# Transformer layer: causal ALiBi attention, then a top-two LoRA-expert projection

A Trainium2 kernel in raw Bass, and a series of changes to it. Each change is traced through the code, then its result is given.

The kernel normalises and projects four chunks of 512 tokens, then walks sixteen steps of one late and one early attention unit of four heads, and ends with the output projection and the expert layer. In a step the tensor engine mixes maximum slots, score tiles and value tiles in the order of `pe_order`; the vector engine reduces the slots into `negm`, the scalar engine takes exponentials into `probs`, and the pool splits the maxima into three bfloat16 parts and masks diagonal tiles. Slots rotate through three PSUM banks, and each one adds one to `slot_free` when the vector engine is done with it. A "turn" slot transposes the split maxima, which the vector engine copies to `m_t` and the sync engine writes to `m_dram`. All ordering between engines is by hand-counted semaphores, with per-trip offsets from `at_loop` inside the loops.

## The inputs

The reference program's inputs, by name, type and shape:

~~~text
L0_attn_hidden_states: float32 [2, 1024, 512]
L0_attn_Wqkv: float32 [512, 544]
L0_attn_Wo: float32 [512, 512]
L0_ffn_W_base: float32 [512, 512]
L0_ffn_b_base: float32 [512]
L0_ffn_W_gate: float32 [8, 512]
L0_ffn_A: float32 [8, 16, 512]
L0_ffn_B: float32 [8, 512, 16]
~~~

## The kernel

This version passes the check below. Parts that the changes do not touch are left out, as marked.

~~~python
from contextlib import ExitStack
import concourse.bass as bass
from concourse import mybir
F32 = mybir.dt.float32
BF16 = mybir.dt.bfloat16
U32 = mybir.dt.uint32
ALU = mybir.AluOpType
ACT = mybir.ActivationFunctionType
AX_X = mybir.AxisListType.X
P = 128
B, S, D = 2, 1024, 512
H, DH = 32, 16
E, R = 8, 16
KC = D // P
CH = 512
QT = CH // P
NCH = B * S // CH
UH = 4
PAIRS = H // UH // 2
NB = 2 * PAIRS
NK = B * NB
NU = 2 * NK
PARTS = ((0, 0), (0, 1), (0, 2), (1, 0), (1, 1), (2, 0))
ROW_ALIBI = len(PARTS) * DH
N_ALIBI = 10
ROW_MAX = ROW_ALIBI + N_ALIBI
ROWS = ROW_MAX + 3
N_STAIR = P // DH - 1
STAIR_ROWS = ROWS + N_STAIR
QSCALE = DH ** -0.5
EPS = 1e-5
VW = 32
TURN_AFTER = 3
LAG = 2
XW = E * R + E
NT = B * S // P
LINKS_PER_TILE = 16
class Chain:
    def __init__(self, eng, sem):
        self.eng, self.sem, self.n, self.i, self.per = eng, sem, 0, None, 0
    def link(self, ins, plain_next=False):
        ins.then_inc(self.sem, 1)
        self.n += 1
        self.eng.wait_ge(self.sem, self.n if self.i is None else self.n + self.i * self.per)
        if plain_next:
            self.eng.nop(nofuse=True)
    def enter(self, i, per):
        self.i, self.per, self.first = i, per, self.n
    def leave(self, times):
        assert self.n - self.first == self.per
        self.n, self.i = self.first + times * self.per, None
def unit(k, late):
    return 2 * k + 1 - late
def max_slots(late):
    full = [[("full", late, t, (j,)) for j in range(UH)] for t in range(QT)]
    diag = [[("diag", late, t, tuple(range(j, j + per))) for j in range(0, UH, per)] for t, per in enumerate((2, 2, 1, 1))]
    if not late:
        return sum(diag, [])
    return full[0] + full[1] + diag[0] + full[2] + diag[1] + full[3] + diag[2] + diag[3]
LATE_SLOTS, EARLY_SLOTS = len(max_slots(1)), len(max_slots(0))
FIRST_SLOTS = max_slots(0) + max_slots(1) + [("turn", 1, None, None)]
SLOTS = max_slots(1) + max_slots(0)
SLOTS.insert(LATE_SLOTS + TURN_AFTER, ("turn", 1, None, None))
SLOTS.insert(TURN_AFTER, ("turn", 0, None, None))
NSL = len(SLOTS)
NSB = 3
LATE_END = LATE_SLOTS + 1
assert len(FIRST_SLOTS) == NSL - 1
def slots_of(k):
    return FIRST_SLOTS if k == 0 else SLOTS if k < NK else [("turn", 0, None, None)]
def slot_index(k, r):
    return r if k == 0 else NSL * k - 1 + r
def reduced(u):
    k, late = u // 2, 1 - u % 2
    if k == 0:
        return EARLY_SLOTS + late * LATE_SLOTS
    return slot_index(k, LATE_END if late else NSL)
def turned_by(u):
    k, late = u // 2, 1 - u % 2
    if late:
        return slot_index(k, slots_of(k).index(("turn", 1, None, None)) + 1)
    return slot_index(k + 1, slots_of(k + 1).index(("turn", 0, None, None)) + 1)
TILES = [(1, t, max(0, P * (t - QT))) for t in range(2 * QT)] + [(0, t, P * t) for t in range(QT)]
NTI = len(TILES)
DIAGS = 2 * QT
HALVES = [2 if CH - off > 256 else 1 for _, _, off in TILES]
SC0 = [sum(HALVES[:n]) for n in range(NTI + 1)]
NSC = SC0[NTI]
def pe_order(k):
    work = []
    for n, (late, t, off) in enumerate(TILES):
        w = CH - off
        if 1 <= k <= NK:
            work.append((UH // HALVES[n] * w, ("scores", k - 1, (n, 0))))
        m, v = (k - 1, n - LAG) if n >= LAG else (k - 2, n - LAG + NTI)
        if 0 <= m < NK:
            work.append((UH * (CH - TILES[v][2]), ("values", m, v)))
        if 1 <= k <= NK and HALVES[n] == 2:
            work.append((UH // 2 * w, ("scores", k - 1, (n, 1))))
        if k == NK + 1 and n == LAG - 1:
            break
    slots = [("slot", k, r) for r in range(len(slots_of(k)))] if k <= NK else []
    cost = [slot_time(slots_of(k)[r]) for _, _, r in slots]
    total = sum(w for w, _ in work)
    out, done, put = [], 0, 0
    for w, piece in work:
        while put < len(slots) and sum(cost[:put + 1]) <= SLOTS_AHEAD * cost[0] + sum(cost) * done / total:
            out.append(slots[put])
            put += 1
        done += w
        out.append(piece)
    return out + slots[put:]
def slot_time(slot):
    kind, _, t, js = slot
    return P if kind == "turn" else CH if kind == "full" else len(js) * (P * (t + 1) + CH // 8)
OUT_AMONG = [(1, 1), (2, 1), (3, 1), (4, 1), (7, 0), (9, 0), (10, 0), (11, 0)]
TURN_AT = 9
def first_slots():
    out, r = {}, 0
    for (c, m), n in FIRST_COUNTS.items():
        out[c, m] = range(r, r + n)
        r += n
    assert r == len(FIRST_SLOTS)
    return out
FIRST_COUNTS = {(2, 0): 4, (2, 1): 4, (2, 2): 4, (2, 3): 4, (2, 4): 6, (3, 0): 7, (3, 1): 6, (3, 2): 5, (3, 3): 1}
RING = [(c, m) if m != "v" else (c - 1, 5) for c in range(NCH) for m in ([0, "v", 1, 2, 3, 4] if c else range(5))] + [(NCH - 1, 5)]
SLOTS_AHEAD = 1.0
assert NSC % 2 == 0 and NSL % NSB == 0 and NTI % 4 == 0
def build(nc, x, wqkv, wo, wb, ag, lora, bias, ident_in, identb_in, future_in, kmask_in, kalibi_in, qalibi_in, stair_in, iota_in, out):
    with ExitStack() as ctx:
        def sb(name, shape, dt=F32):
            return ctx.enter_context(nc.sbuf_tensor(name, shape, dt))
        def sem(name):
            return ctx.enter_context(nc.semaphore(name))
        q_dram = nc.dram_tensor("q_dram", (NCH, 3, D, CH), BF16, kind="Internal").ap()
        m_dram = nc.dram_tensor("m_dram", (NU, 3, UH * QT, P), BF16, kind="Internal").ap()
        o_dram = nc.dram_tensor("o_dram", (NU, P, CH), F32, kind="Internal").ap()
        sum_dram = nc.dram_tensor("sum_dram", (NU, UH, CH), F32, kind="Internal").ap()
        rcp_dram = nc.dram_tensor("rcp_dram", (NU, UH, CH), F32, kind="Internal").ap()
        AR = PAIRS * CH
# ... lines 141 to 143 left out
        def heads_of(c):
            return arena[:, c * 2 * AR:c * 2 * AR + AR].rearrange("p (g q) -> p g q", g=PAIRS)
        def rcps_of(c):
            return arena[:, c * 2 * AR + AR:(c + 1) * 2 * AR].rearrange("p (g q) -> p g q", g=PAIRS)
        work = sb("work", [P, 4 * UH * CH])
        probs = work[:, :].rearrange("p (r j q) -> p r j q", r=4, j=UH)
# ... lines 150 to 153 left out
        def x2_of(c):
            at = k_tmp[:, 0:QT * D] if c == 0 else work[:, (c - 1) * QT * D:c * QT * D]
            return at.rearrange("p (n d) -> p n d", d=D)
        x_sb = sb("x_sb", [P, 2, QT, D])
        k_op = sb("k_op", [P, B, S], BF16)
# ... lines 159 to 178 left out
        newt = sb("newt", [P, QT])
        negm = sb("negm", [P, 2, 2, UH * QT])
        m_part = sb("m_part", [P, 2, 3, UH * QT], BF16)
        m_rest = sb("m_rest", [P, UH * QT])
# ... lines 183 to 195 left out
        psum = ctx.enter_context(nc.psum_tensor("psum", [P, 8, 512], F32))
# ... lines 197 to 207 left out
        turned = sem("turned")
        xnT_ready = sem("xnT_ready")
        proj_full = sem("proj_full")
        proj_free = sem("proj_free")
        q_hi_ready = sem("q_hi_ready")
        q_split = sem("q_split")
        q_stored = sem("q_stored")
        vt_full = sem("vt_full")
        v_ready = sem("v_ready")
        k_ready = sem("k_ready")
        dve_chain = sem("dve_chain")
        q_loaded = sem("q_loaded")
        slot_full = sem("slot_full")
        slot_free = sem("slot_free")
        pool_chain = sem("pool_chain")
        m_split = sem("m_split")
        m_stored = sem("m_stored")
        m_loaded = sem("m_loaded")
        s_full = sem("s_full")
        exp_done = sem("exp_done")
        diag_done = sem("diag_done")
        pv_done = sem("pv_done")
        o_copied = sem("o_copied")
        o_stored = sem("o_stored")
        sums_in = sem("sums_in")
        rcp_ready = sem("rcp_ready")
        rcp_stored = sem("rcp_stored")
        heads_in = [sem(f"heads_in{c}") for c in range(NCH)]
        x2_in = [sem(f"x2_in{c}") for c in range(NCH)]
        att_ready = sem("att_ready")
        y_full = sem("y_full")
# ... lines 239 to 258 left out
        N_W, N_C, N_W2 = 5, 8, 5
        def at_loop(base, i, per):
            return base if i is None else base + i * per
        def unit_col(u, j, i):
            g, s = (u % (2 * NB)) // 4, (u // 2) % 2
            return at_loop((((PAIRS * (1 - u % 2) + g) * 2 + s) * UH + j) * CH, i, 2 * UH * CH)
        @block.sync
        def _(sp):
# ... lines 267 to 282 left out
            def load_queries(c):
                sp.wait_ge(q_loaded, 16 * 6 * c)
                sp.wait_ge(q_stored, 16 * 4 * (c + 1))
                for n, (a, _) in enumerate(PARTS):
                    sp.dma_start(q_op_pairs[DH * n:DH * (n + 1), c % 2].rearrange("d g (h q) -> d (g h) q", q=CH),
                                 q_dram[c, a].rearrange("(h d) q -> d h q", d=DH)).then_inc(q_loaded, 16)
            def load_pair(g, i=None):
                sp.wait_ge(q_loaded, at_loop(16 * 12 * (1 + g), i, 16 * 12))
                plain_next()
                sp.wait_ge(s_full, at_loop(NSC * 2 * (g + 1), i, 2 * NSC))
                plain_next()
                gi = at_loop(g, i, 1)
                for late in range(2):
                    for n, (a, _) in enumerate(PARTS):
                        sp.dma_start(q_op_pairs[DH * n:DH * (n + 1), late, bass.ds(gi, 1)].rearrange("d g (h q) -> d (g h) q", q=CH),
                                     q_dram[NCH // 2 + late, a, bass.ds(gi * P, P)].rearrange("(h d) q -> d h q", d=DH)
                                     ).then_inc(q_loaded, 16)
            def plain_next():
                sp.nop(nofuse=True)
            def store_unit(u, i=None):
                uu = at_loop(u, i, 4)
                sp.wait_ge(o_copied, at_loop(u + 1, i, 4))
                plain_next()
                if u:
                    sp.wait_ge(o_stored, at_loop(32 * u, i, 128))
                    plain_next()
                sp.dma_start(o_dram[bass.ds(uu, 1)].rearrange("u p q -> (u p) q"), o_sb[:, u % 2]).then_inc(o_stored, 16)
                ones = DH * (1 - (u // 2) % 2)
                sp.dma_start(sum_dram[bass.ds(uu, 1)].rearrange("u j q -> (u j) q"),
                             o_sb[ones:P:VW, u % 2]).then_inc(o_stored, 16)
            def max_rows(u, i=None):
                uu = at_loop(u, i, 4)
                sp.wait_ge(slot_free, at_loop(turned_by(u), i, 2 * NSL))
                plain_next()
                sp.dma_start(m_dram[bass.ds(uu, 1)].rearrange("u a n q -> (u a n) q"), m_t[:, u % 2]).then_inc(m_stored, 16)
# ... lines 318 to 324 left out
            def load_sums(b):
                sp.wait_ge(o_stored, 32 * 2 * NB * (b + 1))
                if b:
                    sp.wait_ge(rcp_stored, 16 * b)
                sp.dma_start(sums[:], sum_dram[2 * NB * b:2 * NB * (b + 1)].rearrange("u j (s q) -> (u j s) q", s=2)
                             ).then_inc(sums_in, 16)
            def store_rcps(b):
                sp.wait_ge(rcp_ready, b + 1)
                sp.dma_start(rcp_dram[2 * NB * b:2 * NB * (b + 1)].rearrange("u j (s q) -> (u j s) q", s=2), sums[:]
                             ).then_inc(rcp_stored, 16)
# ... lines 335 to 346 left out
            def step(k, i=None):
                if k >= 2:
                    store_unit(2 * k - 3, i)
                if 1 <= k <= NK:
                    max_rows(2 * k - 1, i)
                if k < NK:
                    max_rows(2 * k, i)
                if 1 <= k <= NK:
                    store_unit(2 * k - 2, i)
            load_queries(0)
# ... lines 357 to 380 left out
            with sp.Fori(0, PAIRS - 2) as i:
                step(NB + 4, i)
                step(NB + 5, i)
            step(NK)
            step(NK + 1)
            sp.wait_ge(pv_done, NTI * NK)
            load_sums(1)
            sp.dma_start(x2_of(1), x_rows[1]).then_inc(x2_in[1], 16)
# ... lines 389 to 400 left out
        def _(pe):
            def transposes(c, tiles=range(QT)):
                for t in tiles:
                    n = QT * c + t
                    pe.wait_ge(xn_ready, n + 1)
                    if n >= 2:
                        pe.wait_ge(xnT_ready, n - 1)
                    for k in range(KC):
                        last = nc.tensor.transpose(psum[:, NSB + n % 2, k * P:(k + 1) * P],
                                                   x_sb[:, c % 2, t, k * P:(k + 1) * P], ident[:])
                    last.then_inc(turned, 1)
            def ring_bank(c, m):
                n = RING.index((c, m))
                if n >= 3:
                    old_c, old_m = RING[n - 3]
                    if old_m < 5:
                        pe.wait_ge(proj_free, 5 * old_c + old_m + 1)
                    else:
                        pe.wait_ge(v_ready, old_c + 1)
                return psum[:, 5 + n % 3]
# ... lines 421 to 432 left out
            def values(c):
                bank = ring_bank(c, 5)
                pe.wait_ge(proj_free, 5 * c + 5)
                for t in range(QT):
                    last = nc.tensor.transpose(bank[:, 112 * t:112 * (t + 1)], kv[:, t * P:(t + 1) * P], ident[0:112, 0:112])
                last.then_inc(vt_full, 1)
            def max_slot(k, r, i):
                kind, late, t, js = slots_of(k)[r]
                idx, per = slot_index(k, r), 2 * NSL
                if idx >= NSB:
                    pe.wait_ge(slot_free, at_loop(idx - NSB + 1, i, per))
                bank = psum[:, idx % NSB]
                if kind == "turn":
# ... lines 446 to 462 left out
            def scores(m, at, i):
# ... lines 464 to 470 left out
                if idx >= 2:
                    pe.wait_ge(exp_done, at_loop(idx - 1, i, 2 * NSC))
                for a in range(heads):
                    col = unit_col(unit(m, late), heads * hp + a, i) + off
# ... lines 475 to 499 left out
            def step(k, i=None):
                for what, m, n in pe_order(k):
                    if k == 1 and what == "scores" and n == (0, 1):
                        values(NCH - 1)
                    if k == NK and what == "scores" and n in OUT_AMONG:
                        tile, g = divmod(OUT_AMONG.index(n), PAIRS)
                        out_proj(tile, None, (g,))
                    if k == NK and what == "scores" and n == (TURN_AT, 0):
                        turn_xn2(0, None)
                    {"slot": max_slot, "scores": scores, "values": values_product}[what](m, n, i)
            def out_proj(n, i, some=range(PAIRS)):
                if n == 0 and 0 in some:
                    pe.wait_ge(slot_free, NSL * NK - 1)
                pe.wait_ge(att_ready, at_loop(n + 1, i, 2))
                if n >= 2:
                    pe.wait_ge(x1_ready, at_loop(n - 1, i, 2))
                for g in some:
                    last = nc.tensor.matmul(psum[:, n % 2], att[:, n % 2, g, :], wo_sb[:, g, :], start=(g == 0), stop=(g == PAIRS - 1))
                if g == PAIRS - 1:
                    last.then_inc(y_full, 1)
            def turn_xn2(n, i):
                pe.wait_ge(xn2_ready, at_loop(n + 1, i, 2))
                if n >= 2:
                    pe.wait_ge(xn2T_ready, at_loop(n - 1, i, 2))
                for k in range(KC):
                    last = nc.tensor.transpose(psum[:, 2 + n % 2, k * P:(k + 1) * P], xn2[:, n % 2, k * P:(k + 1) * P], ident[:])
                last.then_inc(turned2, 1)
            def base_and_lora_in(n, i):
                pe.wait_ge(xn2T_ready, at_loop(n + 1, i, 2))
                if n >= 1:
                    pe.wait_ge(hw_ready, at_loop(n, i, 2))
                for k in range(KC):
                    last = nc.tensor.matmul(psum[:, 4, 0:XW], xn2T[:, n % 2, k, :], ag_sb[:, k, :], start=(k == 0), stop=(k == KC - 1))
                last.then_inc(h_full, 1)
                if n >= 2:
                    pe.wait_ge(y_ready, at_loop(n - 1, i, 2))
                for k in range(KC):
                    nc.tensor.matmul(psum[:, 6 + n % 2], xn2T[:, n % 2, k, :], wb_sb[:, k, :], start=(k == 0), stop=False)
            def turn_hw(n, i):
                pe.wait_ge(hw_ready, at_loop(n + 1, i, 2))
                if n >= 1:
                    pe.wait_ge(hwT_ready, at_loop(n, i, 2))
                nc.tensor.transpose(psum[:, 5, 0:P], hw[:, n % 2], ident[:]).then_inc(hw_turned, 1)
            def lora_out(n, i):
                pe.wait_ge(hwT_ready, at_loop(n + 1, i, 2))
                nc.tensor.matmul(psum[:, 6 + n % 2], hwT[:, n % 2], lora_sb[:], start=False, stop=True).then_inc(z_full, 1)
# ... lines 546 to 594 left out
        def _(act):
            def rstd_first(c):
                act.wait_ge(var_ready, c + 1)
                nc.scalar.activation(lnv[:], ve[:], ACT.Ln).then_inc(ln_done, 1)
                act.wait_ge(ln_done, c + 1)
                nc.scalar.activation(rstd[:], lnv[:], ACT.Exp, scale=-0.5).then_inc(rstd_guess, 1)
            def xnT_copies(c, tiles=range(QT)):
                for t in tiles:
                    n = QT * c + t
                    act.wait_ge(turned, n + 1)
                    if t == 0 and c >= 2:
                        act.wait_ge(proj_full, 5 * (c - 1))
                    nc.scalar.copy(xnT[:, c % 2, :, t * P:(t + 1) * P],
                                   psum[:, NSB + n % 2].rearrange("p (k q) -> p k q", k=KC)).then_inc(xnT_ready, 1)
            def query_hi(c, m):
                n = 4 * c + m
                act.wait_ge(proj_full, 5 * c + m + 1)
                if n >= 2:
                    act.wait_ge(q_split, n - 1)
                if n >= 4:
                    act.wait_ge(q_stored, 16 * (n - 3))
                nc.scalar.mul(q4[:, n % 2], psum[:, 5 + RING.index((c, m)) % 3], QSCALE).then_inc(proj_free, 1)
                act.wait_ge(proj_free, 5 * c + m + 1)
                nc.scalar.copy(qpart[:, n % 4, 0], q4[:, n % 2]).then_inc(q_hi_ready, 1)
            def keys_values(c):
                act.wait_ge(proj_full, 5 * c + 5)
                if c:
                    act.wait_ge(k_ready, c)
                    act.wait_ge(vt_full, c)
                nc.scalar.copy(kv[:], psum[0:112, 5 + RING.index((c, 4)) % 3]).then_inc(proj_free, 1)
            act.dma_start(ident[:], ident_in).then_inc(ident_in_sem, 16)
            act.dma_start(kmask[:], kmask_in).then_inc(w_in, 16)
# ... lines 627 to 630 left out
            for c in range(NCH):
                for m in range(4):
                    query_hi(c, m)
                    if m == 1 and c + 2 < NCH:
                        rstd_first(c + 2)
                    if m in (1, 2) and c + 1 < NCH:
                        xnT_copies(c + 1, (2 * m - 2, 2 * m - 1))
                keys_values(c)
            def exps(m, n, i):
                w = CH - TILES[n][2]
                if NTI * m + n == 2:
                    act.wait_ge(q_stored, 16 * 4 * NCH)
# ... lines 643 to 645 left out
                for hp in range(HALVES[n]):
                    idx = NSC * m + SC0[n] + hp
                    act.wait_ge(s_full, at_loop(idx + 1, i, 2 * NSC))
                    b0 = NSB + 2 * (idx % 2)
                    if heads == 2:
                        src = psum[:, b0:b0 + 2, 0:w]
                    else:
                        src = psum[:, b0:b0 + 2].rearrange("p b q -> p (b q)")[:, 0:UH * w].rearrange("p (j q) -> p j q", j=UH)
                    nc.scalar.activation(probs[:, n % 4, heads * hp:heads * (hp + 1), 0:w], src, ACT.Exp).then_inc(exp_done, 1)
                    if hp == 0 and n == LAG - 1 and m:
                        copy_unit(2 * m - 1, i)
                    if hp == 0 and n == 2 * QT + LAG - 1:
                        copy_unit(2 * m, i)
            def copy_unit(u, i=None):
                act.wait_ge(pv_done, at_loop(NTI * (u // 2) + (NTI if u % 2 else 2 * QT), i, 2 * NTI))
                if u >= 2:
                    act.wait_ge(o_stored, at_loop(32 * (u - 1), i, 128))
                nc.scalar.copy(o_sb[:, u % 2], psum[:, 7]).then_inc(o_copied, 1)
            def step(k, i=None):
                m = k - 1
                for n in range(NTI):
                    exps(m, n, i)
                    if k == NK and n == 7:
                        guess(0, None)
                    if k == NK and n == TURN_AT:
                        copy_xn2T(0, None)
                    if k == NK and n == NTI - 1:
                        guess(1, None)
            def guess(n, i):
                act.wait_ge(var2_ready, at_loop(n + 1, i, 2))
                nc.scalar.activation(ff[:, n % 2, 2:3], ff[:, n % 2, 1:2], ACT.Ln).then_inc(ln2_done, 1)
                act.wait_ge(ln2_done, at_loop(n + 1, i, 2))
                nc.scalar.activation(ff[:, n % 2, 3:4], ff[:, n % 2, 2:3], ACT.Exp, scale=-0.5).then_inc(guess2, 1)
            def copy_xn2T(n, i):
                act.wait_ge(turned2, at_loop(n + 1, i, 2))
                if n >= 2:
                    act.wait_ge(z_full, at_loop(n - 1, i, 2))
                nc.scalar.copy(xn2T[:, n % 2], psum[:, 2 + n % 2].rearrange("p (k q) -> p k q", k=KC)).then_inc(xn2T_ready, 1)
            def second_weight(n, i):
                act.wait_ge(gap_ready, at_loop(n + 1, i, 2))
                nc.scalar.activation(ff[:, n % 2, 6:7], ff[:, n % 2, 5:6], ACT.Exp).then_inc(e2_ready, 1)
            def copy_hwT(n, i):
                act.wait_ge(hw_turned, at_loop(n + 1, i, 2))
                if n >= 2:
                    act.wait_ge(z_full, at_loop(n - 1, i, 2))
                nc.scalar.copy(hwT[:, n % 2], psum[:, 5, 0:P]).then_inc(hwT_ready, 1)
            def ffn_step(n, i=None):
                if 2 <= n <= NT:
                    copy_xn2T(n - 1, i)
                if 2 <= n:
                    copy_hwT(n - 2, i)
                if 2 <= n < NT:
                    guess(n, i)
                if 1 <= n <= NT:
                    second_weight(n - 1, i)
            step(1)
            for b in range(B):
# ... lines 703 to 705 left out
                with act.Fori(0, PAIRS - 1) as i:
                    step(NB * b + 2, i)
                    step(NB * b + 3, i)
            step(NK)
            copy_unit(NU - 1)
            for n in range(QT):
# ... lines 712 to 719 left out
        def _(dve):
# ... lines 721 to 723 left out
            def newton(r, v, t):
                link(nc.vector.tensor_tensor(t, r, r, ALU.mult))
                link(nc.vector.tensor_tensor(t, t, v, ALU.mult))
                link(nc.vector.tensor_scalar(t, t, -0.5, 1.5, ALU.mult, ALU.add))
                link(nc.vector.tensor_tensor(r, r, t, ALU.mult))
            def statistics(c):
# ... lines 730 to 738 left out
                link(last)
                nc.vector.tensor_scalar(ve[:], mv[:, :, 1], EPS, None, ALU.add).then_inc(var_ready, 1)
            def normalised(c, tiles):
                if tiles[0] == 0:
                    dve.wait_ge(rstd_guess, c + 1)
                    dve.wait_ge(var_ready, c + 1)
                    newton(rstd[:], ve[:], newt[:])
                for t in tiles:
                    nc.vector.tensor_scalar(x_sb[:, c % 2, t], x_sb[:, c % 2, t], mv[:, t, 0:1], rstd[:, t:t + 1],
                                            ALU.subtract, ALU.mult).then_inc(xn_ready, 1)
            def split_queries(c, m):
                n = 4 * c + m
                dve.wait_ge(q_hi_ready, n + 1)
                link(nc.vector.tensor_tensor(q4[:, n % 2], q4[:, n % 2], qpart[:, n % 4, 0], ALU.subtract))
                link(nc.vector.tensor_copy(qpart[:, n % 4, 1], q4[:, n % 2]))
                nc.vector.tensor_tensor(qpart[:, n % 4, 2], q4[:, n % 2], qpart[:, n % 4, 1], ALU.subtract).then_inc(q_split, 1)
            def split_keys(c, piece):
# ... lines 756 to 766 left out
                elif piece == 5:
                    link(nc.vector.scalar_tensor_tensor(k_sum[:], k_part[:, 1], kmask[0:96, 1:2], k_sum[:], ALU.mult, ALU.add))
                else:
                    nc.vector.scalar_tensor_tensor(k_op[0:96, c // 2, (c % 2) * CH:(c % 2 + 1) * CH], k_part[:, 2],
                                                   kmask[0:96, 2:3], k_sum[:], ALU.mult, ALU.add).then_inc(k_ready, 1)
            KEY_PIECES = 7
            def copy_values(c):
                dve.wait_ge(vt_full, c + 1)
                v = psum[:, 5 + RING.index((c, 5)) % 3, 0:QT * 112].rearrange("p (t n) -> p t n", t=QT)[:, :, 96:112]
                nc.vector.tensor_copy(v_op[:, QT * c:QT * (c + 1), 0, 0:DH], v)
                nc.vector.tensor_copy(v_op[:, QT * c:QT * (c + 1), 1, DH:VW], v).then_inc(v_ready, 1)
            def step(k, i=None, some=range(NSL)):
                for r in some:
                    kind, late, t, js = slots_of(k)[r]
                    idx = slot_index(k, r)
                    if kind == "turn":
                        u = 2 * k if late else 2 * k - 1
                        dve.wait_ge(slot_full, at_loop(idx + 1, i, 2 * NSL))
                        if u >= 2:
                            dve.wait_ge(m_stored, at_loop(16 * (u - 1), i, 64))
                        nc.vector.tensor_copy(m_t[:, u % 2], psum[0:3 * UH * QT, idx % NSB, 0:P]).then_inc(slot_free, 1)
                        continue
                    dve.wait_ge(slot_full, at_loop(idx + 1, i, 2 * NSL))
                    width = P * (t + 1) if kind == "diag" else CH
                    where = 1 if kind == "full" else 0
                    if kind == "diag":
                        if late and js[0] == 0:
                            done = slot_index(k, slots_of(k).index(("full", 1, t, (UH - 1,))) + 1)
                            dve.wait_ge(slot_free, at_loop(done, i, 2 * NSL))
                        if i is not None:
                            dve.nop(nofuse=True)
                        for a, j in enumerate(js):
                            keys = psum[:, idx % NSB, a * width:(a + 1) * width]
                            last = nc.vector.tensor_tensor_reduce(keys, keys, future[:, CH - width:CH], -1.0,
                                                                  negm[:, 1, 1, j * QT + t:j * QT + t + 1] if late else 3e38, ALU.add, ALU.min,
                                                                  negm[:, late, 0, j * QT + t:j * QT + t + 1])
                        last.then_inc(slot_free, 1)
                        continue
                    dst = negm[:, late, where, :].rearrange("p (j t) -> p j t", t=QT)[:, js[0]:js[-1] + 1, t]
                    nc.vector.tensor_reduce(dst, psum[:, idx % NSB, 0:len(js) * width].rearrange("p (a k) -> p a k", a=len(js)),
                                            AX_X, ALU.max, negate=True).then_inc(slot_free, 1)
            def reciprocals(b):
                dve.wait_ge(sums_in, 16 * (b + 1))
                nc.vector.reciprocal(sums[:], sums[:]).then_inc(rcp_ready, 1)
            dve.wait_ge(ones_set, 1)
            for c in range(2):
                statistics(c)
                normalised(c, range(QT))
            dve.wait_ge(w_in, 16 * N_W)
            dve.wait_ge(c_in, 16 * N_C)
            among = first_slots()
            for c in range(NCH):
                for m in range(5):
                    for n, r in enumerate(among.get((c, m), ())):
                        step(0, None, (r,))
                        if n < KC and m * KC + n < KEY_PIECES:
                            split_keys(c - 1, m * KC + n)
                    if m == 0 and c:
                        copy_values(c - 1)
                    if m < 4:
                        split_queries(c, m)
                    if c + 2 < NCH and m < 3:
                        if m == 0:
                            statistics(c + 2)
                        else:
                            normalised(c + 2, (0, 1) if m == 1 else (2, 3))
                if c == 0:
                    for piece in range(KEY_PIECES):
                        split_keys(0, piece)
            copy_values(NCH - 1)
            for piece in range(KEY_PIECES):
                step(1, None, range(2 * piece, 2 * piece + 2))
                split_keys(NCH - 1, piece)
            step(1, None, range(2 * KEY_PIECES, NSL))
            for b in range(B):
                if b:
                    step(NB * b)
                    step(NB * b + 1)
                    step(NB * b + 2)
                    reciprocals(0)
                    step(NB * b + 3)
                with dve.Fori(0, PAIRS - 1 - b) as i:
                    step(NB * b + 2 + 2 * b, i)
                    step(NB * b + 3 + 2 * b, i)
            step(NK, None, range(1))
            def residual(n, i):
                dve.wait_ge(y_full, at_loop(n + 1, i, 2))
                if n >= 2:
                    dve.wait_ge(x1b_ready, at_loop(n - 1, i, 2))
                nc.vector.tensor_tensor(x1[:, n % 2], x2_of(n // QT)[:, bass.ds(at_loop(n % QT, i, 2), 1)].rearrange("p n d -> p (n d)"), psum[:, n % 2], ALU.add).then_inc(x1_ready, 1)
                dve.wait_ge(x1_ready, at_loop(n + 1, i, 2))
                link(nc.vector.bn_stats(stats[:, n % 2], x1[:, n % 2]), plain_next=True)
                link(nc.vector.bn_aggr(mv[:, n % 2], stats[:, n % 2]))
                nc.vector.tensor_scalar(ff[:, n % 2, 1:2], mv[:, n % 2, 1:2], EPS, None, ALU.add).then_inc(var2_ready, 1)
            def norm2(n, i):
                dve.wait_ge(guess2, at_loop(n + 1, i, 2))
                newton(ff[:, n % 2, 3:4], ff[:, n % 2, 1:2], ff[:, n % 2, 4:5])
                if n >= 2:
                    dve.wait_ge(turned2, at_loop(n - 1, i, 2))
                nc.vector.tensor_scalar(xn2[:, n % 2], x1[:, n % 2], mv[:, n % 2, 0:1], ff[:, n % 2, 3:4],
                                        ALU.subtract, ALU.mult).then_inc(xn2_ready, 1)
            def route_first(n, i):
                f = ff[:, n % 2]
                dve.wait_ge(h_full, at_loop(n + 1, i, 2))
                link(nc.vector.tensor_copy(f[:, 8:16], psum[:, 4, E * R:XW]), plain_next=True)
                link(nc.vector.max(f[:, 16:24], f[:, 8:16]), plain_next=True)
                link(nc.vector.max_index(idx8[:, n % 2], f[:, 16:24], f[:, 8:16]))
                link(nc.vector.tensor_copy(f[:, 24:32], idx8[:, n % 2]))
                nc.vector.tensor_tensor(f[:, 5:6], f[:, 17:18], f[:, 16:17], ALU.subtract).then_inc(gap_ready, 1)
            def route_second(n, i):
                f = ff[:, n % 2]
                dve.wait_ge(e2_ready, at_loop(n + 1, i, 2))
                link(nc.vector.tensor_scalar(f[:, 7:8], f[:, 6:7], 1.0, None, ALU.add))
                link(nc.vector.reciprocal(f[:, 32:33], f[:, 7:8]))
                link(nc.vector.tensor_tensor(f[:, 33:34], f[:, 32:33], f[:, 6:7], ALU.mult))
                link(nc.vector.tensor_scalar(f[:, 40:48], iota[:], f[:, 24:25], f[:, 32:33], ALU.is_equal, ALU.mult))
                link(nc.vector.tensor_scalar(f[:, 48:56], iota[:], f[:, 25:26], f[:, 33:34], ALU.is_equal, ALU.mult))
                link(nc.vector.tensor_tensor(f[:, 56:64], f[:, 40:48], f[:, 48:56], ALU.add))
                if n >= 2:
                    dve.wait_ge(hw_turned, at_loop(n - 1, i, 2))
# ... lines 887 to 889 left out
            def finish(n, i):
                dve.wait_ge(z_full, at_loop(n + 1, i, 2))
                dve.wait_ge(x1b_ready, at_loop(n + 1, i, 2))
                if n >= 2:
                    dve.wait_ge(out_sem[n % 2], at_loop(16 * (n // 2), i, 16))
                nc.vector.tensor_tensor(y_sb[:, n % 2], x1b[:, n % 2], psum[:, 6 + n % 2], ALU.add).then_inc(y_ready, 1)
            def ffn_step(n, i=None):
                if n < NT:
# ... lines 898 to 919 left out
            ffn_step(NT)
            ffn_step(NT + 1)
        @block.gpsimd
        def _(pool):
            def store_queries(c, m):
                n = 4 * c + m
                pool.wait_ge(q_split, n + 1)
                if n:
                    pool.wait_ge(q_stored, 16 * n)
                pool.dma_start(q_dram[c, :, P * m:P * (m + 1)].rearrange("a r q -> r a q"),
                               qpart[:, n % 4]).then_inc(q_stored, 16)
            def plain_next():
                pool.nop(nofuse=True)
            def split_max(u, i):
                late = 1 - u % 2
                pool.wait_ge(slot_free, at_loop(reduced(u), i, 2 * NSL))
                plain_next()
                k = 4 * u
                m, mp = negm[:, late, 0, :], m_part[:, u % 2]
                nc.gpsimd.tensor_copy(mp[:, 0], m).then_inc(pool_chain, 1)
                pool.wait_ge(pool_chain, at_loop(k + 1, i, 16))
                nc.gpsimd.tensor_tensor(out=m_rest[:], in0=m, in1=mp[:, 0], op=ALU.subtract).then_inc(pool_chain, 1)
                pool.wait_ge(pool_chain, at_loop(k + 2, i, 16))
                plain_next()
                nc.gpsimd.tensor_copy(mp[:, 1], m_rest[:]).then_inc(pool_chain, 1)
                pool.wait_ge(pool_chain, at_loop(k + 3, i, 16))
                nc.gpsimd.tensor_tensor(out=m_rest[:], in0=m_rest[:], in1=mp[:, 1], op=ALU.subtract).then_inc(pool_chain, 1)
                pool.wait_ge(pool_chain, at_loop(k + 4, i, 16))
                plain_next()
                nc.gpsimd.tensor_copy(mp[:, 2], m_rest[:]).then_inc(m_split, 1)
            def zero_future(m, late, i):
                for n, (l, t, off) in enumerate(TILES):
                    if l != late or t < QT * late:
                        continue
                    pool.wait_ge(exp_done, at_loop(NSC * m + SC0[n + 1], i, 2 * NSC))
                    plain_next()
                    d = probs[:, n % 4, :, 0:P]
                    nc.gpsimd.affine_select(out=d, in_=d, compare_op=ALU.is_ge, fill=0.0, base=0,
                                            pattern=[[0, UH], [1, P]], channel_multiplier=-1).then_inc(diag_done, 1)
            def step(k, i=None):
                for late in (1, 0):
                    if k:
                        zero_future(k - 1, late, i)
                    if k < NK:
                        split_max(unit(k, late), i)
                    if k == NK - 1 and late:
                        pool.wait_ge(heads_in[0], 16 * 4 * UH)
                        normalise(0, None)
                        normalise(1, None)
            def normalise(n, i):
                c = n // QT
                if n >= 2:
                    pool.wait_ge(y_full, at_loop(n - 1, i, 2))
                tok = bass.ds(at_loop((n % QT) * P, i, 2 * P), P)
                nc.gpsimd.tensor_tensor(out=att[:, n % 2], in0=heads_of(c)[:, :, tok], in1=rcps_of(c)[:, :, tok],
                                        op=ALU.mult).then_inc(att_ready, 1)
            def add_bias(n, i):
                pool.wait_ge(x1_ready, at_loop(n + 1, i, 2))
                if n >= 2:
                    pool.wait_ge(y_ready, at_loop(n - 1, i, 2))
                nc.gpsimd.tensor_tensor(out=x1b[:, n % 2], in0=x1[:, n % 2], in1=bias_sb[:], op=ALU.add).then_inc(x1b_ready, 1)
            def ffn_step(n, i=None):
                if 2 <= n < NT:
                    normalise(n, i)
                if n:
                    add_bias(n - 1, i)
            for c in range(NCH):
                for m in range(4):
                    if c == NCH - 1 and m == 2:
                        split_max(0, None)
                    store_queries(c, m)
            split_max(1, None)
            for b in range(B):
                if b:
                    step(NB * b)
                step(NB * b + 1)
                with pool.Fori(0, PAIRS - 1 - b) as i:
                    step(NB * b + 2, i)
                    step(NB * b + 3, i)
            step(NK - 2)
            step(NK - 1)
            step(NK)
            pool.wait_ge(w2_in, 16 * N_W2)
            for n in range(QT):
                ffn_step(n)
            for c in range(1, NCH):
                pool.wait_ge(heads_in[c], 16 * 4 * UH)
                with pool.Fori(0, QT // 2) as i:
                    for s in range(2):
                        ffn_step(QT * c + s, i)
            ffn_step(NT)
def constants():
    import numpy as np
    bf16 = np.dtype("bfloat16")
    def parts(a, n):
        out, rest = [], np.asarray(a, np.float64)
        for _ in range(n):
            out.append(rest.astype(np.float32).astype(bf16))
            rest = rest - out[-1].astype(np.float64)
        return out
    slopes = ((2.0 ** (-(2.0 ** (3 - np.log2(H))))) ** np.arange(1, H + 1)).astype(np.float32).astype(np.float64)
    pos = np.arange(S, dtype=np.float64)
# ... lines 1022 to 1027 left out
    kmask = np.zeros((P, 3), np.float32)
    for n, (_, b) in enumerate(PARTS):
        kmask[DH * n:DH * (n + 1), b] = 1.0
    return {
        "ident": np.eye(P, dtype=np.float32),
        "identb": np.eye(P, dtype=np.float32).astype(bf16),
        "future": np.triu(np.full((P, CH), -1e30, np.float32), CH - P + 1) + 0.0,
        "kmask": kmask,
        "kalibi": k_rows,
        "qalibi": q_rows,
        "stair": np.tile([np.where(pos[:P] < r, -1e30, 0.0) for r in stairs], (1, H * QT)).astype(bf16),
        "iota": np.broadcast_to(np.arange(E, dtype=np.float32), (P, E)).copy(),
    }
def kernel(L0_attn_hidden_states, L0_attn_Wqkv, L0_attn_Wo, L0_ffn_W_base, L0_ffn_b_base, L0_ffn_W_gate, L0_ffn_A, L0_ffn_B):
# ... lines 1042 to 1058 left out
    for name, a in arrays.items():
        a = np.ascontiguousarray(a)
        fed[f"in_{name}"] = a
        args.append(nc.dram_tensor(f"in_{name}", a.shape, mybir.dt.from_np(a.dtype), kind="ExternalInput").ap())
    out = nc.dram_tensor("out", (B * S, D), F32, kind="ExternalOutput").ap()
    build(nc, *args, out)
    r = run(nc, [fed], core_ids=[0])
    return r.results[0]["out"].reshape(B, S, D)
~~~

## The check

Each version is built for the chip and then run in the instruction-level simulator with its race detector on. The run must end, and the outputs must be finite and agree with the reference within bounds. A version can fail by a data race (a PSUM bank conflict among them), a semaphore race, a deadlock, NaN or inf, wrong values, a read of memory that it has not written, or a refusal by the build. The simulator fills memory that was never written with NaN and refuses most reads of bytes that still belong to an earlier tile.

## Change 1, to the kernel above

~~~diff
--- before.py
+++ after.py
@@ -52,11 +52,13 @@
 def unit(k, late):
     return 2 * k + 1 - late
 def max_slots(late):
-    full = [[("full", late, t, (j,)) for j in range(UH)] for t in range(QT)]
-    diag = [[("diag", late, t, tuple(range(j, j + per))) for j in range(0, UH, per)] for t, per in enumerate((2, 2, 1, 1))]
-    if not late:
-        return sum(diag, [])
-    return full[0] + full[1] + diag[0] + full[2] + diag[1] + full[3] + diag[2] + diag[3]
+    out = []
+    if late:
+        out += [("full", late, t, (j,)) for t in range(QT) for j in range(UH)]
+    for t in range(QT):
+        per = 2 if t < 2 else 1
+        out += [("diag", late, t, tuple(range(j, j + per))) for j in range(0, UH, per)]
+    return out
 LATE_SLOTS, EARLY_SLOTS = len(max_slots(1)), len(max_slots(0))
 FIRST_SLOTS = max_slots(0) + max_slots(1) + [("turn", 1, None, None)]
 SLOTS = max_slots(1) + max_slots(0)
~~~

The change rewrites `max_slots` so that a late unit runs all sixteen full slots before any diagonal slot, while an early unit keeps its diagonal order. Two things are to be checked: whether the `slot_free` wait before each late diagonal group still covers the full slots whose `negm` columns it reads, and whether `reduced` and `turned_by` still give the right counts for the `SLOTS` and `FIRST_SLOTS` built from the new lists.

With the early turn inserted at 3, the last full slot of group `t` stands at 4t + 4 of `SLOTS`, so `done` is 42k + 4, 42k + 8, 42k + 12 and 42k + 16. The diagonal groups begin at 17, 19, 21 and 25, behind all of these. Every slot adds one to `slot_free`, only on the vector engine. The Trainium skill ("PSUM — Partial Sum Buffer") calls that queue strict FIFO and says an attached increment fires on completion, so `done` covers the four full slots that wrote columns `j * QT + t` of `negm[:, 1, 1`. Later slots of the group queue behind that wait. For `k` = 0 the counts are 16, 20, 24 and 28, and the diagonals start at 28.

The lists still hold 28 late and 12 early slots, so `NSL` is 42 and `LATE_END` 29. `reduced` gives 42k + 28 and 42k + 41, or 40 and 12 for `k` = 0. The turns remain at 3 and 32, so `turned_by` gives 42k + 33 - 1 for a late unit and 42(k + 1) + 3 for an early one, except 41 for the first late unit and 672 for the last early one. Each count stands behind the slots it names.

Verdict: it passes the check.

Result: the version passed the check.

## Change 2, to the kernel above

~~~diff
--- before.py
+++ after.py
@@ -790,9 +790,8 @@
                     width = P * (t + 1) if kind == "diag" else CH
                     where = 1 if kind == "full" else 0
                     if kind == "diag":
-                        if late and js[0] == 0:
-                            done = slot_index(k, slots_of(k).index(("full", 1, t, (UH - 1,))) + 1)
-                            dve.wait_ge(slot_free, at_loop(done, i, 2 * NSL))
+                        if late and slots_of(k)[r - 1][0] != "diag":
+                            dve.wait_ge(slot_free, at_loop(idx, i, 2 * NSL))
                         if i is not None:
                             dve.nop(nofuse=True)
                         for a, j in enumerate(js):
~~~

The change makes a late diagonal slot wait on `slot_free` only when the slot before it is not diagonal, and then for every earlier slot. Two things are to be checked: whether the last diagonal group, which follows another diagonal group, is covered by an earlier wait for the `negm` columns it reads, and whether `idx` is the `slot_free` count of all preceding slots, inside the loops too.

In `SLOTS` the late slots run full 0 and 1, diagonal 0, full 2, diagonal 1, full 3, then diagonals 2 and 3 back to back. The first slots of diagonals 0, 1 and 2 are 9, 15 and 21; each follows a full slot and waits. Diagonal 3 begins at 25 behind slot 24, a diagonal, and does not wait. Its columns come from full 3, slots 17 to 20. The wait at 21 is for `idx` = 42k + 20, a count that includes slot 20, and slot 25 queues behind it. The Trainium skill ("VectorE: DVE Perf Modes") says the pipeline drain does not make a same-engine read after write safe and that a semaphore does, and this one supplies it. For `k` = 0 the wait at 32 covers full 3 at 28 to 31.

Each slot, turns included, adds exactly one to `slot_free`. Step 0 has 41 slots and `slot_index` starts step `k` at 42k - 1, so `idx` equals the number of preceding slots. A loop trip runs two steps, 84 slots, and `at_loop(idx, i, 2 * NSL)` adds 84 per trip. All awaited increments are earlier in the vector engine's own stream, so the wait cannot block for good.

Verdict: it passes the check.

Result: the version passed the check.

## Change 3, to the kernel above

~~~diff
--- before.py
+++ after.py
@@ -122,7 +122,7 @@
         r += n
     assert r == len(FIRST_SLOTS)
     return out
-FIRST_COUNTS = {(2, 0): 4, (2, 1): 4, (2, 2): 4, (2, 3): 4, (2, 4): 6, (3, 0): 7, (3, 1): 6, (3, 2): 5, (3, 3): 1}
+FIRST_COUNTS = {(2, 0): 4, (2, 1): 4, (2, 2): 4, (2, 3): 4, (2, 4): 6, (3, 0): 7, (3, 1): 6, (3, 2): 6}
 RING = [(c, m) if m != "v" else (c - 1, 5) for c in range(NCH) for m in ([0, "v", 1, 2, 3, 4] if c else range(5))] + [(NCH - 1, 5)]
 SLOTS_AHEAD = 1.0
 assert NSC % 2 == 0 and NSL % NSB == 0 and NTI % 4 == 0
@@ -848,7 +848,6 @@
                 with dve.Fori(0, PAIRS - 1 - b) as i:
                     step(NB * b + 2 + 2 * b, i)
                     step(NB * b + 3 + 2 * b, i)
-            step(NK, None, range(1))
             def residual(n, i):
                 dve.wait_ge(y_full, at_loop(n + 1, i, 2))
                 if n >= 2:
@@ -985,9 +984,9 @@
                     add_bias(n - 1, i)
             for c in range(NCH):
                 for m in range(4):
+                    store_queries(c, m)
                     if c == NCH - 1 and m == 2:
                         split_max(0, None)
-                    store_queries(c, m)
             split_max(1, None)
             for b in range(B):
                 if b:
~~~

The change moves the first late turn from `(3, 3)` to `(3, 2)` in `FIRST_COUNTS`, removes the vector engine's `step(NK, None, range(1))`, and puts `store_queries` before `split_max(0, None)`. Two things are to be checked: whether the `q_split` count awaited by `store_queries(3, 2)` can arrive before the turn that needs `split_max(0, None)`, and whether `slot_free` still reaches the count `max_rows` awaits for the last unit.

The new counts put slots 35 to 40 at `(3, 2)`, and slot 40 is the late turn. On the vector engine these precede `split_queries(3, 2)`, so only fourteen `split_queries` calls, `n` = 0 to 13, lie ahead of the turn. On the pool `store_queries(3, 2)` has `n` = 14 and waits for `q_split` 15, and `split_max(0, None)` now stands behind it. The turn carries the 48 split rows of unit 0, which only that call fills in `m_part`. The circle is closed: the pool holds at `q_split` 14 of 15; the fifteenth increment lies behind the vector engine's wait for `slot_full` 41; the tensor engine's turn needs the split; the split lies behind the pool's wait.

With `step(NK, None, range(1))` gone, the vector engine's slots add up to 41 + 15 * 42 = 671, while `turned_by(31)` is 672. That is a second fault: `max_rows(31)` could never pass. It belongs to step 16, though, and the circle above stops three engines during the projections of chunk 3, so the run deadlocks there first.

Verdict: it deadlocks.

Result: the version deadlocked.

~~~text
DeadlockException: Deadlock detected!
simulate(): machine quiescent with 52 timeline(s) still parked — deadlock:
  core 0 I-1174: parked on DeviceAcquire { device: Engine { engine: PE, component: WAIT_STAGE }, role: OTHER, parts: DeviceParts { mask: 65535, mode: 0 } }
  core 0 I-1174: parked on SemWait { wait: SyncWait { sync_type: semaphore, id: 130, ant_name: Some("m_split"), wait_mode: sem_ge_imm, wait_value: Some(1), wait_reg: None }, receive_overhead_ns: 29 }
  core 0 I-1176: parked on DeviceAcquire { device: Engine { engine: PE, component: WAIT_STAGE }, role: OTHER, parts: DeviceParts { mask: 65535, mode: 0 } }
  core 0 I-1177: parked on DeviceAcquire { device: Engine { engine: PE, component: WAIT_STAGE }, role: OTHER, parts: DeviceParts { mask: 65535, mode: 0 } }
[cut]
~~~
